# A change to a kernel

A Trainium2 kernel in raw Bass. Each change is traced through the code before it is run; then its result is given, and at the end why.

## The inputs

From the reference program:

~~~python
kernel_name = 'mk_gps_d2_gnn_r8_18c931'
~~~

The reference program's inputs, by name, type and shape:

~~~text
x: float32 [6250, 256]
src: int32 [100000]
dst: int32 [100000]
edge_weight: float32 [100000]
L0_gnn_W_l: float32 [256, 256]
L0_gnn_b_l: float32 [256]
L0_gnn_W_r: float32 [256, 256]
L0_gnn_b_r: float32 [256]
L0_gnn_att: float32 [8, 32]
L0_gnn_bias: float32 [256]
L0_mix_Wq: float32 [256, 256]
L0_mix_bq: float32 [256]
L0_mix_Wk: float32 [256, 256]
L0_mix_bk: float32 [256]
L0_mix_Wv: float32 [256, 256]
L0_mix_bv: float32 [256]
L0_mix_Wfc: float32 [256, 256]
L0_mix_bfc: float32 [256]
L0_ffn_Wg: float32 [256, 8]
L0_ffn_bg: float32 [8]
L0_ffn_W1: float32 [8, 256, 512]
L0_ffn_b1: float32 [8, 512]
L0_ffn_W2: float32 [8, 512, 256]
L0_ffn_b2: float32 [8, 256]
L1_gnn_W1: float32 [256, 64]
L1_gnn_b1: float32 [64]
L1_gnn_W2: float32 [64, 256]
L1_gnn_b2: float32 [256]
L1_mix_w_qkv: float32 [256, 768]
L1_mix_b_qkv: float32 [768]
L1_mix_kln_g: float32 [32]
L1_mix_kln_b: float32 [32]
L1_mix_vln_g: float32 [32]
L1_mix_vln_b: float32 [32]
L1_mix_w1: float32 [256, 256]
L1_mix_b1: float32 [256]
L1_mix_w2: float32 [256, 256]
L1_mix_b2: float32 [256]
L1_ffn_gate_w: float32 [256, 8]
L1_ffn_gate_b: float32 [8]
L1_ffn_w1: float32 [8, 256, 1024]
L1_ffn_b1: float32 [8, 1024]
L1_ffn_w2: float32 [8, 1024, 256]
L1_ffn_b2: float32 [8, 256]
~~~

## The kernel

This version passes the check below. Parts that the changes do not touch are left out, as marked.

~~~python
from contextlib import ExitStack
import numpy as np
import concourse.bass as bass
from concourse import mybir
ALU = mybir.AluOpType
ACT = mybir.ActivationFunctionType
AX = mybir.AxisListType
F32 = mybir.dt.float32
BF16 = mybir.dt.bfloat16
I32 = mybir.dt.int32
U32 = mybir.dt.uint32
P = 128
N = 6250
D = 256
# ... lines 15 to 17 left out
KC = D // P
# ... lines 19 to 23 left out
GS = 8
# ... lines 25 to 41 left out
MH = 64
NE = 8
# ... lines 44 to 48 left out
CT = (CAP + P - 1) // P
FMAX = 3.4028234e38
REG = NP + P
RW = 2 * D + 2
TW = D + 2
assert NS % CH == 0 and LAST < P and NB % 7 == 0
assert GS == 8 and RING % GS == 0 and 2 * NB * NE <= NS and 2 * NB * MH + RING * MH <= 2 * CL and TG == 2 * NB and NG > TG
class Chain:
    def __init__(self, eng, sem):
        self.eng, self.sem, self.base, self.n, self.first = eng, sem, 0, 0, 0
    def did(self, ins):
        ins.then_inc(self.sem, 1)
        self.n += 1
    def sync(self):
        self.eng.wait_ge(self.sem, self.base + self.n)
    def begin(self, per):
        self.first, self.per, self.n = self.base + self.n, per, 0
    def at(self, k):
        self.base, self.n = self.first + k * self.per, 0
# ... lines 68 to 70 left out
def pipeline(eng, count, unroll, *stages):
    stages = [(stage + (count,))[0:3] for stage in stages]
    most = max(lag for lag, _, _ in stages)
    def emit(k):
        for lag, work, n in stages:
            if 0 <= k - lag < n:
                work(k - lag, (k - lag) % unroll, (k - lag) // unroll)
    first = -(-most // unroll) + 1
    last = min(n for _, _, n in stages) // unroll
    if last - first < 2:
        first = last = 0
    for k in range(first * unroll):
        emit(k)
    if last > first:
        with eng.Fori(first, last) as i:
            for j in range(unroll):
                for lag, work, _ in stages:
                    work(i * unroll + (j - lag), (j - lag) % unroll, i + (j - lag) // unroll)
    for k in range(last * unroll, count + most):
        emit(k)
# ... lines 91 to 98 left out
def edge_steps(nc, m, a):
    with ExitStack() as ctx:
# ... lines 101 to 143 left out
        turned, turnedback, chain = m.sem("es_turned"), m.sem("es_turnedback"), m.sem("es_chain")
# ... lines 145 to 149 left out
        with nc.Block() as block:
            @block.sync
            def _(sp):
                tiles = a["dst"][0:(NT - 1) * P].rearrange("(t e) -> e t", e=P)
                sp.dma_start(ends[:, 0, 0:NT - 1], tiles[0:1, :], allow_slow_non_contiguous=True).then_inc(endsin, 16)
                sp.dma_start(ends[:, 1, 0:NT - 1], tiles[P - 1:P, :], allow_slow_non_contiguous=True).then_inc(endsin, 16)
# ... lines 156 to 168 left out
                sp.dma_start(m.btab_d.rearrange("(j p) -> p j", p=P), bint[:, :], allow_slow_non_contiguous=True).then_inc(stored, 16)
# ... lines 170 to 172 left out
                sp.dma_start(m.stab_d.rearrange("(j p) -> p j", p=P), sint[:, :], allow_slow_non_contiguous=True).then_inc(stored, 16)
                sp.wait_ge(planned, 4)
                sp.dma_start(m.need_d.rearrange("(j p) -> p j", p=P), nint[:, :], allow_slow_non_contiguous=True).then_inc(stored, 16)
# ... lines 176 to 187 left out
            def _(pool):
                nc.gpsimd.memset(m.ident[:, :], 0.0).then_inc(identset, 1)
# ... lines 190 to 201 left out
                for j in range(SJ):
                    at = bass.IndirectOffsetOnAxis(ap=tidx[:, j:j + 1], axis=0)
# ... lines 204 to 342 left out
def load_projections(act, m, a):
# ... lines 344 to 347 left out
    for out, w in ((bl[:, 0:D], "L0_gnn_b_l"), (br[:, 0:D], "L0_gnn_b_r")):
        act.dma_start(out, a[w].partition_broadcast(P)).then_inc(m.weighted, 16)
    for out, w in ((bcol[:, 0, :], "L0_gnn_b_l"), (bcol[:, 1, :], "L0_gnn_b_r")):
        act.dma_start(out, a[w].rearrange("(c p) -> p c", p=P), allow_slow_non_contiguous=True).then_inc(m.weighted, 16)
    act.dma_start(attc[:, :], a["L0_gnn_att"].rearrange("h c -> (h c)").rearrange("(c p) -> p c", p=P), allow_slow_non_contiguous=True).then_inc(m.weighted, 16)
def project_nodes(nc, m, a):
    with ExitStack() as ctx:
# ... lines 355 to 368 left out
        xt_ps, xl_ps, xr_ps, gram_ps = bank[0:2], bank[2:4], bank[4:6], bank[6:8]
# ... lines 370 to 375 left out
        with nc.Block() as block:
            @block.sync
            def _(sp):
# ... lines 379 to 382 left out
                sp.dma_start(m.need, ends_of_groups, allow_slow_non_contiguous=True).then_inc(m.stored, 16)
# ... lines 384 to 406 left out
            def _(dve):
# ... lines 408 to 447 left out
                ins.then_inc(s["consts"], 1)
            @block.scalar
            def _(act):
                finish_stats(None, act, 1, nc, m, st, None, s["var"], s["std"])
                def evacuate(k, u, r):
                    act.wait_ge(s["xt_made"], k + 1)
# ... lines 454 to 456 left out
                    nc.scalar.copy(xt[:, u, :], xt_ps[u][:, 0:D]).then_inc(s["xt_ready"], 1)
                pipeline(act, NB, 2, (0, evacuate))
            @block.tensor
            def _(pe):
# ... lines 461 to 471 left out
                def turn(k, u, r):
# ... lines 473 to 477 left out
                    last.then_inc(s["xt_made"], 1)
# ... lines 479 to 487 left out
                def gram(k, u, r):
                    rows = LAST if isinstance(k, int) and k == NB - 1 else P
                    first, final = isinstance(k, int) and k == 0, isinstance(k, int) and k == NB - 1
# ... lines 491 to 496 left out
def score_edges(nc, m, a):
    with ExitStack() as ctx:
# ... lines 499 to 518 left out
        with nc.Block() as block:
# ... lines 520 to 587 left out
            def _(act):
                act.dma_start(attb[:, :], a["L0_gnn_att"].rearrange("h c -> (h c)").partition_broadcast(P)).then_inc(s["att_in"], 16)
# ... lines 590 to 600 left out
                for g in range(CH + late):
                    spread(g, g % 2, g // 2)
                    if g >= late:
                        c = g - late
                        act.dma_start(key[c * H:(c + 1) * H, :], kd[c].partition_broadcast(H)).then_inc(s["keys"], 16)
# ... lines 606 to 625 left out
def normalise_edges(nc, m, a):
    with ExitStack() as ctx:
# ... lines 628 to 635 left out
        s = {n: m.sem("ne_" + n) for n in "blank blanked w ln logw turned back cols rowps rows colps exps exped unturned done chain".split()}
# ... lines 637 to 649 left out
        with nc.Block() as block:
            @block.gpsimd
            def _(pool):
                nc.gpsimd.memset(blank[:, :, 0:RW - 1], 0.0).then_inc(s["blank"], 1)
                nc.gpsimd.memset(blank[:, :, RW - 1:RW], 1.0e6).then_inc(s["blank"], 1)
# ... lines 655 to 676 left out
            def _(sp):
# ... lines 678 to 681 left out
                sp.dma_start(bq[:, :], a["L0_mix_bq"].rearrange("(c p) -> p c", p=P), allow_slow_non_contiguous=True).then_inc(s["weights"], 16)
                sp.dma_start(m.fbias[:, :], a["L0_gnn_bias"].partition_broadcast(P)).then_inc(s["weights"], 16)
                sp.dma_start(bfc[:, :], a["L0_mix_bfc"].partition_broadcast(P)).then_inc(s["weights"], 16)
                sp.wait_ge(s["blank"], 2)
                slots = m.buf1_d.rearrange("(q p b) d -> q p b d", p=P, b=16)
                for q in range(NE * CT // 16):
                    sp.dma_start(slots[q], blank[:, :, :].to_broadcast([P, 16, RW])).then_inc(s["blanked"], 16)
# ... lines 689 to 853 left out
def aggregate_edges(nc, m, a):
    with ExitStack() as ctx:
# ... lines 856 to 863 left out
        s = {n: m.sem("ae_" + n) for n in "in0 in1 in2 in3 oh_apart oh_ready low_ready high_ready ex_ready summed added zeroed".split()}
# ... lines 865 to 945 left out
def of_block(t, k):
    return t[:, bass.ds(k, 1), :].rearrange("p a d -> p (a d)")
def expert_weights0(nc, m, ctx):
    FC = F0 // P
# ... lines 950 to 954 left out
    m.b2_0 = ctx.enter_context(nc.sbuf_tensor("b2_0", [P, NE, D], F32))
def expert_loads0(m, a):
    part = lambda c: slice(c * P, (c + 1) * P)
    first = [(m.w1_0[:, c, e * F0:(e + 1) * F0], a["L0_ffn_W1"][e, part(c), :]) for c in range(KC) for e in range(NE)]
    second = [(m.w2_0[c][:, e * D:(e + 1) * D], a["L0_ffn_W2"][e, part(c), :]) for c in range(F0 // P) for e in range(NE)]
    biases = [(m.b1_0[:, e, :], a["L0_ffn_b1"][e].partition_broadcast(P)) for e in range(NE)]
    return first + second + biases
def attend_and_route0(nc, m, a):
    with ExitStack() as ctx:
# ... lines 964 to 967 left out
        RX = 7
        rden = sb("rden", [P, NB, H])
        xs3, xm3 = sb("xs", [P, 3, D]), sb("xm", [P, 3, D])
# ... lines 971 to 983 left out
        xs = [xs3[:, u, :] for u in range(3)] + [m.b2_0[:, u, :] for u in range(4)]
        xm = [xm3[:, u, :] for u in range(3)] + [m.b2_0[:, 4 + u, :] for u in range(4)]
        bank = [ctx.enter_context(nc.psum_tensor(f"ar_bank{i}", [P, 512], F32)) for i in range(8)]
        s = {n: m.sem("ar_" + n) for n in ("weights masks sqrt_in sqrt chain divided biased mixed res_ready stat var std "
                                           "xn_ready xt_made xt_ready g_made g_back counted totals t_ready f_ready slots sent0 sent1 "
                                           "experts biases ended blanked").split()}
        x_in, xm_in = [m.sem(f"ar_x{u}") for u in range(RX)], [m.sem(f"ar_xm{u}") for u in range(RX)]
# ... lines 991 to 999 left out
        with nc.Block() as block:
            @block.sync
            def _(sp):
                for k in range(NB):
# ... lines 1004 to 1007 left out
                    sp.dma_start(xs[k % RX][0:n, :], a["x"][k * P:k * P + n, :]).then_inc(x_in[k % RX], 16)
                    if k == 2:
                        sp.dma_start(wg[:, :, :], a["L0_ffn_Wg"].rearrange("(c p) n -> p c n", p=P)).then_inc(s["weights"], 16)
                        sp.dma_start(bg[:, :], a["L0_ffn_bg"].partition_broadcast(P)).then_inc(s["weights"], 16)
                sp.wait_ge(s["mixed"], NB)
                for e in range(NE):
                    sp.dma_start(m.b2_0[:, e, :], a["L0_ffn_b2"][e].partition_broadcast(P)).then_inc(s["biases"], 16)
# ... lines 1015 to 1022 left out
                sp.wait_ge(s["biases"], 16 * NE)
# ... lines 1024 to 1056 left out
            def _(dve):
# ... lines 1058 to 1066 left out
                def divide(k):
                    x = rows_of(k).rearrange("p (h c) -> p h c", h=H)
                    V.tensor_tensor(x, x, rden[:, k, :].unsqueeze(2).to_broadcast([P, H, HC]), ALU.mult).then_inc(s["divided"], 1)
# ... lines 1070 to 1117 left out
                def choose(g):
                    present = wide(valid[:, G * g:G * g + G])
                    dve.wait_ge(s["g_made"], G * (g + 1))
                    V.tensor_tensor(score[:, :, :], gates(g), bg[:, :].unsqueeze(1).to_broadcast([P, G, NE]), ALU.add).then_inc(s["g_back"], 1)
# ... lines 1122 to 1134 left out
                def place(g):
# ... lines 1136 to 1156 left out
                    V.tensor_tensor(m.slots[:, :, G * g:G * g + G], sf[:, :, :],
                                    absent[:, G * g:G * g + G].unsqueeze(1).to_broadcast([P, 2, G]), ALU.add).then_inc(s["slots"], 1)
# ... lines 1159 to 1221 left out
            def _(act):
# ... lines 1223 to 1225 left out
                def normal_turned(k):
                    act.wait_ge(s["xt_made"], k + 1)
# ... lines 1228 to 1243 left out
            def _(pe):
                def mix(k):
# ... lines 1246 to 1250 left out
                    pe.wait_ge(x_in[k % RX], 16 * (k // RX + 1))
                    nc.tensor.matmul(bank[k % 3][:, 0:D], m.ident[:, :], xs[k % RX], start=False, stop=True).then_inc(s["mixed"], 1)
                def turn_normal(k):
# ... lines 1254 to 1259 left out
                    last.then_inc(s["xt_made"], 1)
# ... lines 1261 to 1288 left out
def experts0(nc, m, a):
    with ExitStack() as ctx:
        def sb(name, shape, dt=F32):
            return ctx.enter_context(nc.sbuf_tensor("e0_" + name, shape, dt))
        FC = F0 // P
        w1, b1, w2, b2 = m.w1_0, m.b1_0, m.w2_0, m.b2_0
        xs, xt = sb("xs", [P, 2, TW]), sb("xt", [P, 2, D])
        which, idx = sb("which", [P, T0]), sb("idx", [P, T0], U32)
# ... lines 1297 to 1299 left out
        xt_ps, h_ps, ht_ps, y_ps = bank[0:2], bank[2:4], bank[4:6], bank[6:8]
        s = {n: m.sem("e0_" + n) for n in ("x0 x1 y0 y1 xt_made xt_ready h_made hb_ready hg_ready ht_made ht_ready "
                                           "y_made y_ready chosen indexed issued").split()}
        x_in, y_out = [s["x0"], s["x1"]], [s["y0"], s["y1"]]
        with nc.Block() as block:
            @block.sync
            def _(sp):
                row = []
                def load(j, u, r):
                    if at_least(j, 2):
                        sp.wait_ge(s["xt_made"], j - 1)
                        sp.wait_ge(s["indexed"], j - 1)
                    if u == 0:
                        row[:] = rows_at(nc, m, mybir.EngineType.SP, j, 2)
                    sp.dma_start(xs[:, u, :], m.buf0_d[bass.ds(row[u], P), :]).then_inc(x_in[u], 16)
                pipeline(sp, T0, 2, (0, load))
            @block.vector
            def _(dve):
                V = nc.vector
                def index(j, u, r):
                    dve.wait_ge(x_in[u], 16 * (r + 1))
                    V.tensor_scalar(which[:, bass.ds(j, 1)], xs[:, u, TW - 1:TW], m.erow[:, bass.ds(j, 1)], float(NP),
                                    ALU.not_equal, ALU.mult).then_inc(s["chosen"], 1)
                    dve.wait_ge(s["chosen"], j + 1)
                    V.tensor_tensor(idx[:, bass.ds(j, 1)], which[:, bass.ds(j, 1)], xs[:, u, TW - 2:TW - 1], ALU.add).then_inc(s["indexed"], 1)
                bias1_e = []
                def bias1(j, u, r):
# ... lines 1327 to 1332 left out
                    V.tensor_tensor(hb[:, :], h_ps[u][:, :], of_block(b1, e), ALU.add).then_inc(s["hb_ready"], 1)
                def turned(j, u, r):
                    dve.wait_ge(s["ht_made"], j + 1)
                    if at_least(j, 2):
                        dve.wait_ge(s["y_made"], j - 1)
                    V.tensor_copy(ht[:, u, :], ht_ps[u][:, :]).then_inc(s["ht_ready"], 1)
                bias2_e = []
                def bias2(j, u, r):
# ... lines 1341 to 1343 left out
                    dve.wait_ge(s["y_made"], j + 1)
                    if at_least(j, 2):
                        dve.wait_ge(y_out[u], 16 * r)
                    V.tensor_tensor(y[:, u, :], y_ps[u][:, 0:D], of_block(b2, e), ALU.add).then_inc(s["y_ready"], 1)
                pipeline(dve, T0, 2, (0, index), (2, bias1), (3, turned), (4, bias2))
            @block.gpsimd
            def _(pool):
                for j in range(T0):
                    pool.wait_ge(s["indexed"], j + 1)
                    pool.sem_inc(s["issued"], 1)
                    pool.wait_ge(s["y_ready"], j + 1)
                    nc.gpsimd.indirect_dma_start(m.y0_d, bass.IndirectOffsetOnAxis(ap=idx[:, j:j + 1], axis=0), y[:, j % 2, :], None,
                                                 bounds_check=2 * NP - 1, oob_is_err=False).then_inc(y_out[j % 2], 16)
                for u in range(2):
                    pool.wait_ge(y_out[u], 16 * T0 // 2)
            @block.scalar
            def _(act):
                def evacuate(j, u, r):
                    act.wait_ge(s["xt_made"], j + 1)
                    if at_least(j, 2):
                        act.wait_ge(s["h_made"], j - 1)
                    nc.scalar.copy(xt[:, u, :], xt_ps[u][:, 0:D]).then_inc(s["xt_ready"], 1)
# ... lines 1366 to 1372 left out
            def _(pe):
                def turn(j, u, r):
                    pe.wait_ge(x_in[u], 16 * (r + 1))
# ... lines 1376 to 1379 left out
                    last.then_inc(s["xt_made"], 1)
# ... lines 1381 to 1400 left out
                def down(j, u, r):
# ... lines 1402 to 1405 left out
                    if at_least(j, 2):
                        pe.wait_ge(s["y_ready"], j - 1)
# ... lines 1408 to 1410 left out
                    last.then_inc(s["y_made"], 1)
                pipeline(pe, T0, 2, (0, turn), (2, up), (4, down), (3, turn_h))
def combine_and_project(nc, m, a):
    with ExitStack() as ctx:
# ... lines 1415 to 1422 left out
        s = {n: m.sem("cp_" + n) for n in ("y0 y1 used stat chain weights var std xn_ready xt_made xt_ready "
# ... lines 1424 to 1427 left out
        with nc.Block() as block:
# ... lines 1429 to 1447 left out
            def _(dve):
# ... lines 1449 to 1451 left out
                def combine(g, u, r):
# ... lines 1453 to 1478 left out
                    for i in range(G):
                        k = g * G + i
                        if at_least(g, 1):
                            dve.wait_ge(s["xt_made"], k - (G - 1))
                        V.tensor_scalar(xn[:, i, :], of_block(m.acc, k)[:, 0:D], m.mean[:, bass.ds(k, 1)],
                                        m.rstd[:, bass.ds(k, 1)], ALU.subtract, ALU.mult).then_inc(s["xn_ready"], 1)
                def scale(g, u, r):
                    dve.wait_ge(s["h_made"], G * (g + 1))
                    V.tensor_tensor(m.table[:, bass.ds(g * G, G), :], bank[4 + u][:, 0:G * MH].rearrange("p (b n) -> p b n", n=MH),
                                    m.dinv[:, bass.ds(g * G, G)].unsqueeze(2).to_broadcast([P, G, MH]), ALU.mult).then_inc(s["t_ready"], 1)
                pipeline(dve, NGR, 2, (0, combine), (1, scale))
            @block.scalar
            def _(act):
                def finish(g, u, r):
                    act.wait_ge(s["var"], g + 1)
                    nc.scalar.activation(group(m.tmp1, g), group(m.tmp0, g), ACT.Sqrt).then_inc(s["std"], 1)
                    for i in range(G):
                        k = g * G + i
                        act.wait_ge(s["xt_made"], k + 1)
# ... lines 1498 to 1504 left out
            def _(pe):
                def turn(g, i):
# ... lines 1507 to 1512 left out
                    last.then_inc(s["xt_made"], 1)
# ... lines 1514 to 1529 left out
                pipeline(pe, NGR, 2, (0, work))
def convolve(nc, m, a, which):
    with ExitStack() as ctx:
# ... lines 1533 to 1539 left out
        s = {n: m.sem(f"v{which}_" + n) for n in "in0 in1 tiles_in oh_ready summed added started xt_in weights".split()}
# ... lines 1541 to 1543 left out
        if which == 0:
# ... lines 1545 to 1550 left out
            s.update({n: m.sem("v0_" + n) for n in ("chain centred kv_made kvb_ready squared summed16 var_ready std_ready rstd_ready "
                                                    "kn_ready kv_used scaled biased table stored sums_out").split()})
            mixed = s["kv_made"]
        else:
            w2, b2 = sb("w2", [P, KC, D]), sb("b2", [P, D])
            ht, xb = sb("ht", [P, KC, P]), sb("xb", [P, D])
            wqt, w1 = sb("wqt", [P, KC, D]), sb("w1", [P, KC, D])
            bq, b1 = sb("bq", [P, KC]), sb("b1", [P, KC])
# ... lines 1559 to 1562 left out
            s.update({n: m.sem("v1_" + n) for n in ("ht_made ht_ready out_made xn_ready xb_ready mixed res_ready "
                                                    "fold_in chain kvt t_made t_back m2_made folded").split()})
            mixed = s["ht_made"]
        with nc.Block() as block:
            @block.gpsimd
            def _(pool):
                for g in range(TG):
                    if g >= 2:
                        pool.wait_ge(landed[g % 2], 16 * GS * (g // 2))
                        pool.sem_inc(s["tiles_in"], 1)
# ... lines 1573 to 1577 left out
                for g in (TG - 2, TG - 1):
                    pool.wait_ge(landed[g % 2], 16 * (GS * (g // 2) + min(GS, NT - g * GS)))
                    pool.sem_inc(s["tiles_in"], 1)
            @block.sync
            def _(sp):
                if which == 0:
                    w = a["L1_mix_w_qkv"].rearrange("(c p) (h t d) -> c t p h d", p=P, h=H, t=3)
                    b = a["L1_mix_b_qkv"].rearrange("(h t d) -> t h d", h=H, t=3)
                    for t in range(2):
                        for c in range(KC):
                            sp.dma_start(wkv[:, c, t, :, :], w[c, 1 + t]).then_inc(s["weights"], 16)
                        sp.dma_start(bkv[:, t, :, :], b[1 + t].partition_broadcast(P)).then_inc(s["weights"], 16)
                    sp.dma_start(b1row[:, :], a["L1_gnn_b1"].partition_broadcast(P)).then_inc(s["weights"], 16)
                else:
                    for out, v in ((kg[:, :], a["L1_mix_kln_g"].partition_broadcast(P)), (kb[:, :], a["L1_mix_kln_b"].partition_broadcast(P)),
# ... lines 1593 to 1595 left out
                    for h in range(P // HC):
                        o = slice(h * HC, (h + 1) * HC)
                        for out, v in ((vg, "L1_mix_vln_g"), (vb, "L1_mix_vln_b")):
                            sp.dma_start(out[o, :], a[v].rearrange("(p c) -> p c", c=1), allow_slow_non_contiguous=True).then_inc(s["fold_in"], 16)
                    sp.dma_start(b1[:, :], a["L1_mix_b1"].rearrange("(c p) -> p c", p=P), allow_slow_non_contiguous=True).then_inc(s["fold_in"], 16)
                    for h in range(H):
                        p0 = h * HC % P
                        sp.dma_start(bq[p0:p0 + HC, h * HC // P:h * HC // P + 1],
                                     a["L1_mix_b_qkv"][3 * h * HC:(3 * h + 1) * HC].rearrange("(p c) -> p c", c=1),
                                     allow_slow_non_contiguous=True).then_inc(s["fold_in"], 16)
                    sp.dma_start(w2[:, :, :], a["L1_mix_w2"].rearrange("(c p) n -> p c n", p=P)).then_inc(s["weights"], 16)
                    sp.dma_start(b2[:, :], a["L1_mix_b2"].partition_broadcast(P)).then_inc(s["weights"], 16)
# ... lines 1608 to 1611 left out
                pipeline(sp, NB, 1, (0, load))
# ... lines 1613 to 1618 left out
            def _(dve):
# ... lines 1620 to 1623 left out
                if which == 0:
                    c = Chain(dve, s["chain"])
                    dve.wait_ge(s["weights"], 16 * (2 * (KC + 1) + 1))
                    for w, mean in [(wkv[:, q], wmean[:, q]) for q in range(KC)] + [(bkv, bmean)]:
                        for t in range(2):
                            c.did(V.tensor_reduce(mean[:, t, :], w[:, t, :, :], AX.X, ALU.add))
                            c.sync()
                            c.did(V.scalar_tensor_tensor(w[:, t, :, :], mean[:, t, :].unsqueeze(2).to_broadcast([P, H, HC]),
# ... lines 1632 to 1634 left out
                def one_hot(g, u):
                    if at_least(g, 2):
                        dve.wait_ge(s["summed"], g - 1)
                    V.tensor_tensor(oh[:, u, :, :], iota.unsqueeze(1).to_broadcast([P, GS, P]),
                                    m.dl[:, bass.ds(g * GS, GS)].unsqueeze(2).to_broadcast([P, GS, P]),
                                    ALU.is_equal).then_inc(s["oh_ready"], 1)
                def add(g, u):
                    dve.wait_ge(s["summed"], g + 1)
                    blocks = blocks_of(nc, m, mybir.EngineType.DVE, g * GS, GS)
                    for k in range(GS):
# ... lines 1645 to 1647 left out
                        V.tensor_tensor(of_block(m.agg, blocks[k]), of_block(m.agg, blocks[k]), bank[u][:, k * MH:(k + 1) * MH],
# ... lines 1649 to 1656 left out
                def scale(k, u, r):
# ... lines 1658 to 1663 left out
                    wide = rstd[:, :, :].unsqueeze(3).to_broadcast([P, 2, H, HC])
                    V.tensor_tensor(kn[:, :, 0:P].rearrange("p c (h d) -> p c h d", d=HC),
                                    kvb[:, 0, :, :].rearrange("p (c h) d -> p c h d", c=KC),
                                    rstd[:, 0, :].rearrange("p (c h) -> p c h", c=KC).unsqueeze(3).to_broadcast([P, KC, H // KC, HC]),
# ... lines 1668 to 1676 left out
                def normalise(k, u, r):
                    if at_least(k, 1):
                        dve.wait_ge(s["res_ready"], k)
                    V.tensor_scalar(xb[:, :], of_block(m.acc, k)[:, 0:D], m.mean[:, bass.ds(k, 1)], m.rstd[:, bass.ds(k, 1)],
                                    ALU.subtract, ALU.mult).then_inc(s["xn_ready"], 1)
                    dve.wait_ge(s["xn_ready"], k + 1)
                    V.tensor_tensor(xb[:, :], xb[:, :], b2[:, :], ALU.add).then_inc(s["xb_ready"], 1)
                def finish(k, u, r):
# ... lines 1685 to 1688 left out
                    res = of_block(m.acc, k)[:, 0:D]
                    V.tensor_tensor(res, res, xb[:, :], ALU.add).then_inc(s["res_ready"], 1)
                def refresh():
                    dve.wait_ge(s["added"], NS)
                    part = lambda t, c: t[:, 7 * c:7 * c + 7, :]
                    dinv = lambda c: m.dinv[:, 7 * c:7 * c + 7].unsqueeze(2).to_broadcast([P, 7, MH])
                    n = NB // 7
                    for c in range(n + 2):
                        if c < n:
                            V.tensor_tensor(part(m.agg, c), part(m.agg, c), dinv(c), ALU.mult).then_inc(s["scaled"], 1)
                        if 0 <= c - 1 < n:
                            dve.wait_ge(s["scaled"], c)
                            V.tensor_tensor(part(m.agg, c - 1), part(m.agg, c - 1), b1row[:, :].unsqueeze(1).to_broadcast([P, 7, MH]),
# ... lines 1702 to 1706 left out
                def fold():
                    c = Chain(dve, s["chain"])
                    wide = lambda row: row[:, :].unsqueeze(1).to_broadcast([P, P // HC, HC])
# ... lines 1710 to 1728 left out
                    V.tensor_tensor(m.c2[:, :], b1[:, :], bank[7][:, 0:KC], ALU.add).then_inc(s["folded"], 1)
                conv = ((0, lambda k, u, r: one_hot(2 * k, 0)), (1, lambda k, u, r: add(2 * k + 1, 1)),
                        (0, lambda k, u, r: one_hot(2 * k + 1, 1)), (0, lambda k, u, r: add(2 * k, 0)))
                if which == 0:
                    pipeline(dve, NR, 1, conv[0], conv[1], (1, variance, NB), conv[2], conv[3], (1, scale, NB), (0, add_bias, NB))
                    refresh()
                else:
                    fold()
                    dve.wait_ge(s["weights"], 32)
                    pipeline(dve, NR, 1, conv[0], conv[1], (1, normalise, NB), conv[2], conv[3], (1, finish, NB))
            @block.scalar
            def _(act):
# ... lines 1741 to 1757 left out
                if which == 0:
                    pipeline(act, NB, 1, (1, root), (0, square))
# ... lines 1760 to 1764 left out
                else:
                    act.wait_ge(s["folded"], 2)
                    pipeline(act, NB, 1, (0, gelu))
            @block.tensor
            def _(pe):
                def total(g, u):
# ... lines 1771 to 1774 left out
                    at = slots_of(nc, m, mybir.EngineType.PE, g * GS, GS)
                    pe.wait_ge(s["tiles_in"], tiles)
                    for k in range(GS):
                        last = nc.tensor.matmul(bank[u][:, k * MH:(k + 1) * MH], oh[:, u, k, :], of_block(rows, at[k]),
# ... lines 1779 to 1788 left out
                def sum_kv(k, u, r):
                    rows_ = LAST if isinstance(k, int) and k == NB - 1 else P
                    first, final = isinstance(k, int) and k == 0, isinstance(k, int) and k == NB - 1
                    pe.wait_ge(s["kn_ready"], 2 * k + 2)
                    for q in range(KC):
                        nc.tensor.matmul(bank[4 + q][:, 0:P + 1], vn[0:rows_, q * P:(q + 1) * P], kn[0:rows_, q, :],
                                         start=first, stop=final)
                        last = nc.tensor.matmul(bank[6 + q][:, 0:P], m.ones[0:rows_, :], kn[0:rows_, q, 0:P],
                                                start=first, stop=final)
# ... lines 1798 to 1815 left out
                if which == 0:
                    pe.wait_ge(s["centred"], 1)
                    pipeline(pe, NR, 1, even, (2, sum_kv, NB), (0, project, NB), odd)
                else:
# ... lines 1820 to 1835 left out
                    pipeline(pe, NR, 1, even, (1, down, NB), (0, up, NB), odd)
def finish_and_route1(nc, m, a):
    with ExitStack() as ctx:
# ... lines 1839 to 1844 left out
        xt, disp = sb("xt", [P, 4, D]), sb("disp", [P, 2, G, RW])
# ... lines 1846 to 1852 left out
        s = {n: m.sem("fr_" + n) for n in ("weights masks ones u_ready ut_made ut_ready made res_ready stat chain var std xn_ready "
                                           "xt_made xt_ready g_made g_back l_in exped counted totals t_ready p_ready r_ready slots "
                                           "sent0 sent1 experts res_out").split()}
# ... lines 1856 to 1864 left out
        with nc.Block() as block:
            @block.sync
            def _(sp):
# ... lines 1868 to 1871 left out
                sp.dma_start(bg[:, :], a["L1_ffn_gate_b"].partition_broadcast(P)).then_inc(s["weights"], 16)
                for g in range(NGR):
                    b0, b1 = G * g, min(G * g + G, NB - 1)
                    sp.wait_ge(s["res_ready"], G * (g + 1))
                    sp.dma_start(m.out[b0 * P:b1 * P, :].rearrange("(b p) d -> p b d", p=P), m.acc[:, b0:b1, 0:D]).then_inc(s["res_out"], 16)
# ... lines 1877 to 1879 left out
            def _(pool):
# ... lines 1881 to 1898 left out
                for g in range(NGR):
# ... lines 1900 to 1903 left out
                    for i in range(G):
                        k = G * g + i
                        nc.gpsimd.indirect_dma_start(m.buf1_d, bass.IndirectOffsetOnAxis(ap=m.slots[:, 0, k:k + 1], axis=0),
                                                     disp[:, g % 2, i, :], None, bounds_check=m.buf1_d.shape[0] - 1,
# ... lines 1908 to 1911 left out
            def _(dve):
                c = Chain(dve, s["chain"])
# ... lines 1914 to 1942 left out
                def normalise(g):
# ... lines 1944 to 1948 left out
                    V.tensor_copy(disp[:, g % 2, :, RW - 1], token[:, part]).then_inc(s["t_ready"], 1)
# ... lines 1950 to 1954 left out
                def choose(g):
                    part = slice(G * g, G * g + G)
                    wide = lambda t: t[:, :].unsqueeze(2).to_broadcast([P, G, NE])
                    e8 = m.e8[:, :].unsqueeze(1).to_broadcast([P, G, NE])
                    dve.wait_ge(s["g_made"], G * (g + 1))
                    V.tensor_tensor(score[:, :, :], gates(g), bg[:, :].unsqueeze(1).to_broadcast([P, G, NE]), ALU.add).then_inc(s["g_back"], 1)
# ... lines 1961 to 1972 left out
                    V.tensor_tensor(mask[:, :, :], mask[:, :, :], valid[:, part].unsqueeze(2).to_broadcast([P, G, NE]), ALU.mult)\
                        .then_inc(s["counted"], 1)
                def place(g):
# ... lines 1976 to 1990 left out
                    c.did(V.tensor_tensor(over[:, :, :], slot[:, :, :], limit[:, :].unsqueeze(1).to_broadcast([P, G, NE]), ALU.is_ge))
# ... lines 1992 to 2003 left out
                    V.tensor_copy(disp[:, g % 2, :, RW - 2], m.prob[:, part]).then_inc(s["p_ready"], 1)
# ... lines 2005 to 2025 left out
            def _(act):
# ... lines 2027 to 2034 left out
                def normal_turned(k):
                    act.wait_ge(s["xt_made"], k + 1)
# ... lines 2037 to 2064 left out
            def _(pe):
                def turn(k):
# ... lines 2067 to 2069 left out
                    nc.tensor.matmul(bank[k % 2][:, 0:P], us[:, k % 4, :], m.ident[:, :], start=True, stop=True).then_inc(s["ut_made"], 1)
# ... lines 2071 to 2075 left out
                def turn_normal(k):
# ... lines 2077 to 2079 left out
                    for q in range(KC):
                        last = nc.tensor.transpose(bank[4 + k % 2][:, q * P:(q + 1) * P],
                                                   disp[:, k // G % 2, k % G, q * P:(q + 1) * P], m.ident[:, :])
                    last.then_inc(s["xt_made"], 1)
# ... lines 2084 to 2107 left out
                    if g >= 1:
                        gate(G * g - 1)
                        pe.wait_ge(s["counted"], g)
                        if g >= 3:
                            pe.wait_ge(s["slots"], g - 2)
                        flat = mask[:, :, :].rearrange("p b e -> p (b e)")
                        nc.tensor.matmul(ranks(g - 1), tri[:, :], flat, start=True, stop=True)
                        nc.tensor.matmul(totals(g - 1), m.ones[:, :], flat, start=True, stop=True).then_inc(s["totals"], 1)
def weights1(m):
    W, at = KC * F1, NB * MH
    return (m.big0[:, at:at + 2 * W].rearrange("p (u c f) -> p u c f", u=2, c=KC),
            m.big0[:, at + 2 * W:at + 4 * W].rearrange("p (u f d) -> p u f d", u=2, d=D))
def load_expert_weights1(eng, m, a, u, e, loaded):
    w1, w2 = weights1(m)
    eng.dma_start(w1[:, u, :, :], a["L1_ffn_w1"][bass.ds(e, 1)].rearrange("a (c p) f -> p (a c) f", p=P)).then_inc(loaded, 16)
    eng.dma_start(w2[:, u, :, :], a["L1_ffn_w2"][bass.ds(e, 1)].rearrange("a (f p) d -> p (a f) d", p=P)).then_inc(loaded, 16)
def experts1(nc, m, a):
    with ExitStack() as ctx:
        def sb(name, shape, dt=F32):
            return ctx.enter_context(nc.sbuf_tensor("e1_" + name, shape, dt))
        FC, UT = F1 // P, CT // 2
        UR = UT * P
        used = (UR, CAP - UR)
        NU = 2 * NE
        w1, w2 = weights1(m)
        b1, b2 = sb("b1", [P, NE, FC]), sb("b2", [P, NE, D])
        b1e = sb("b1e", [P, 2, FC])
        room = [m.ex[:, i * UT * RW:(i + 1) * UT * RW] for i in range(3)] + [m.big0[:, 0:UT * RW]]
        xs, xt = [one.rearrange("p (t d) -> p t d", d=RW) for one in room], sb("xt", [P, KC, UR])
        ht, y = sb("ht", [P, FC, UR]), sb("y", [P, 2, UT, D])
        idx = sb("idx", [P, 2, UT], U32)
        consts, bad = sb("consts", [P, 3]), sb("bad", [P, 3, UT, D], mybir.dt.uint8)
# ... lines 2140 to 2158 stand in the diff
                        sp.wait_ge(s["down"], j - 2)
                        load_expert_weights1(sp, m, a, u, e, w_in[u])
                pipeline(sp, NU, 4, (0, load))
            @block.gpsimd
            def _(pool):
                def scatter(j, v, r):
# ... lines 2165 to 2176 stand in the diff
            def _(dve):
                V = nc.vector
                def turned(j, v, r):
                    dve.wait_ge(s["xt_made"], j + 1)
                    if at_least(j, 1):
                        dve.wait_ge(s["h_made"], FC * j)
                    if v % 2 == 0:
                        if at_least(j, 4):
                            dve.wait_ge(s["h_ready"], FC * (j - 2))
# ... lines 2186 to 2192 stand in the diff
                    for t in range(UT):
                        dve.wait_ge(s["y_made"], UT * j + t + 1)
                        V.tensor_tensor(y[:, u, t, :], y_ps[(UT * v + t) % 2][:, 0:D], of_block(b2, e), ALU.add).then_inc(s["y_ready"], 1)
                    V.tensor_copy(idx[:, u, :], xs[v][:, :, RW - 1]).then_inc(s["indexed"], 1)
                    dve.wait_ge(s["y_ready"], UT * (j + 1))
                    c.at(j)
                    yu = y[:, u, :, :]
                    c.did(V.tensor_tensor(yu, yu, xs[v][:, :, 2 * D].unsqueeze(2).to_broadcast([P, UT, D]), ALU.mult))
                    c.sync()
                    c.did(V.tensor_tensor(bad[:, 0], yu, yu, ALU.not_equal))
                    c.did(V.tensor_scalar(bad[:, 1], yu, FMAX, None, ALU.is_gt))
                    c.did(V.tensor_scalar(bad[:, 2], yu, -FMAX, None, ALU.is_lt))
                    for i in range(3):
                        c.sync()
                        dve.sem_inc(s["issued"], 1)
                        c.did(V.copy_predicated(yu, bad[:, i], consts[:, i:i + 1].unsqueeze(2).to_broadcast([P, UT, D])))
                    c.sync()
                    V.tensor_tensor(yu, xs[v][:, :, D:2 * D], yu, ALU.add).then_inc(s["finished"], 1)
                c = Chain(dve, s["chain"])
                for i, v in enumerate((0.0, 10000.0, -10000.0)):
# ... lines 2213 to 2219 stand in the diff
                def relu(j, v, r):
                    if at_least(j, 1):
                        act.wait_ge(s["down"], j)
                    act.wait_ge(s["xt_ready"], KC * (j + 1))
                    for f in range(FC):
                        act.wait_ge(s["h_made"], FC * j + f + 1)
                        nc.scalar.activation(ht[:, f, 0:used[v % 2]], h_ps[f % 2][:, 0:used[v % 2]], ACT.Relu,
                                             bias=b1e[:, v // 2, f:f + 1]).then_inc(s["h_ready"], 1)
                pipeline(act, NU, 4, (0, relu))
# ... lines 2229 to 2235 stand in the diff
                        for t in range(UT):
                            last = nc.tensor.transpose(xt_ps[q][:, t * P:(t + 1) * P], xs[v][:, t, q * P:(q + 1) * P], m.ident[:, :])
                    last.then_inc(s["xt_made"], 1)
                def up(j, v, r):
                    u, n = v // 2, used[v % 2]
                    if v % 2 == 0 and at_least(j, 4):
                        pe.wait_ge(w_in[u], 32 * r)
                    pe.wait_ge(s["xt_ready"], KC * (j + 1))
                    for f in range(FC):
                        if f >= 2 or at_least(j, 1):
                            pe.wait_ge(s["h_ready"], FC * j + f - 1)
                        for q in range(KC):
                            last = nc.tensor.matmul(h_ps[f % 2][:, 0:n], w1[:, u, q, f * P:(f + 1) * P], xt[:, q, 0:n],
                                                    start=(q == 0), stop=(q == KC - 1))
                        last.then_inc(s["h_made"], 1)
                def down(j, v, r):
                    u = v // 2
                    pe.wait_ge(s["h_ready"], FC * (j + 1))
                    for t in range(UT):
                        if t >= 2 or at_least(j, 1):
                            pe.wait_ge(s["y_ready"], UT * j + t - 1)
                        for f in range(FC):
                            last = nc.tensor.matmul(y_ps[(UT * v + t) % 2][:, 0:D], ht[:, f, t * P:(t + 1) * P], w2[:, u, f, :],
                                                    start=(f == 0), stop=(f == FC - 1))
                        last.then_inc(s["y_made"], 1)
                    nc.tensor.transpose(xt_ps[0][0:1, 0:P], m.ident[:, 0:1], m.ident[:, :]).then_inc(s["down"], 1)
                pipeline(pe, NU, 4, (1, up), (0, turn), (1, down))
def memory(nc, ctx):
    m = Chip()
    def sb(name, shape, dt=F32):
        return ctx.enter_context(nc.sbuf_tensor(name, shape, dt))
    def dram(name, shape, dt=F32):
        return nc.dram_tensor(name, shape, dt).ap()
# ... lines 2269 to 2277 left out
    m.ident, m.iota, m.ones = sb("ident", [P, P]), sb("iota", [P, P]), sb("ones", [P, P])
# ... lines 2279 to 2287 left out
    m.buf1_d = dram("buf1_d", [NE * CT * P, RW])
# ... lines 2289 to 2354 left out
~~~

## The check

Each version is built for the chip and then run in the instruction-level simulator with its race detector on. The run must end, and the outputs must be finite and agree with the reference within bounds. A version can fail by a data race, a semaphore race, a deadlock, NaN or inf, wrong values, a read of memory that it has not written, or a refusal by the build. The simulator fills memory that was never written with NaN and refuses most reads of bytes that still belong to an earlier tile.

## Change 1, to the kernel above

~~~diff
--- before.py
+++ after.py
@@ -2140,19 +2140,23 @@
         bank = [ctx.enter_context(nc.psum_tensor(f"e1_bank{i}", [P, 512], F32)) for i in range(8)]
         xt_ps, h_ps, y_ps = bank[0:2], bank[2:5], bank[5:8]
         s = {n: m.sem("e1_" + n) for n in ("biases w0 w1 x0 x1 x2 x3 y0 y1 xt_made xt_ready h_made h_ready down "
-                                           "y_made y_ready indexed finished issued chain").split()}
+                                           "y_made y_ready indexed finished issued chain first0 first1 first2 first3 tile_ready").split()}
         w_in, y_out = [s["w0"], s["w1"]], [s["y0"], s["y1"]]
         x_in = [s[f"x{u}"] for u in range(4)]
         with nc.Block() as block:
             @block.sync
             def _(sp):
-                sp.dma_start(b1[:, :, :], a["L1_ffn_b1"].rearrange("e (f p) -> p e f", p=P), allow_slow_non_contiguous=True)\
-                    .then_inc(s["biases"], 16)
-                sp.dma_start(b2[:, :, :].rearrange("p e f -> p (e f)"), a["L1_ffn_b2"].rearrange("e f -> (e f)").partition_broadcast(P))\
-                    .then_inc(s["biases"], 16)
                 def load(j, v, r):
                     if at_least(j, 4):
                         sp.wait_ge(s["finished"], j - 3)
+                    if isinstance(j, int) and j == 0:
+                        for t in range(UT):
+                            sp.dma_start(xs[v][:, t, :], m.buf1_d[t * P:(t + 1) * P, :]).then_inc(s[f"first{t}"], 16)
+                        sp.dma_start(b1[:, :, :], a["L1_ffn_b1"].rearrange("e (f p) -> p e f", p=P), allow_slow_non_contiguous=True)\
+                            .then_inc(s["biases"], 16)
+                        for e in range(NE):
+                            sp.dma_start(b2[:, e, :], a["L1_ffn_b2"][e].partition_broadcast(P)).then_inc(s["biases"], 16)
+                        return
                     sp.dma_start(xs[v], m.buf1_d[bass.ds(j * UR, UR), :].rearrange("(t p) d -> p t d", p=P)).then_inc(x_in[v], 16)
                     if v % 2 == 0 and at_least(j, 4):
                         u, e = v // 2, 2 * r + v // 2
@@ -2165,12 +2169,18 @@
                     u = v % 2
                     pool.wait_ge(s["indexed"], j + 1)
                     pool.sem_inc(s["issued"], 1)
-                    pool.wait_ge(s["finished"], j + 1)
-                    pool.sem_inc(s["issued"], 1)
+                    last = isinstance(j, int) and j == NU - 1
+                    if not last:
+                        pool.wait_ge(s["finished"], j + 1)
+                        pool.sem_inc(s["issued"], 1)
                     for t in range(UT):
+                        if last:
+                            pool.wait_ge(s["tile_ready"], t + 1)
                         nc.gpsimd.indirect_dma_start(m.out, bass.IndirectOffsetOnAxis(ap=idx[:, u, t:t + 1], axis=0),
                                                      y[:, u, t, :], None, bounds_check=N - 1, oob_is_err=False).then_inc(y_out[u], 16)
-                pipeline(pool, NU, 4, (0, scatter))
+                pipeline(pool, NU - 4, 4, (0, scatter))
+                for j in range(NU - 4, NU):
+                    scatter(j, j % 4, j // 4)
                 for u in range(2):
                     pool.wait_ge(y_out[u], 16 * UT * NU // 2)
             @block.vector
@@ -2186,7 +2196,30 @@
                         V.tensor_copy(b1e[:, v // 2, :], of_block(b1, 2 * r + v // 2))
                     for q in range(KC):
                         V.tensor_copy(xt[:, q, :], xt_ps[q][:, :]).then_inc(s["xt_ready"], 1)
+                def finish_by_tile(j, v, r):
+                    e, u = 2 * r + v // 2, v % 2
+                    dve.wait_ge(y_out[u], 16 * UT * (2 * r + v // 2))
+                    V.tensor_copy(idx[:, u, :], xs[v][:, :, RW - 1]).then_inc(s["indexed"], 1)
+                    for t in range(UT):
+                        yt = y[:, u, t, :]
+                        dve.wait_ge(s["y_made"], UT * j + t + 1)
+                        V.tensor_tensor(yt, y_ps[(UT * v + t) % 2][:, 0:D], of_block(b2, e), ALU.add).then_inc(s["y_ready"], 1)
+                        dve.wait_ge(s["y_ready"], UT * j + t + 1)
+                        c.did(V.tensor_tensor(yt, yt, xs[v][:, t, 2 * D:2 * D + 1].to_broadcast([P, D]), ALU.mult))
+                        c.sync()
+                        c.did(V.tensor_tensor(bad[:, 0, t, :], yt, yt, ALU.not_equal))
+                        c.did(V.tensor_scalar(bad[:, 1, t, :], yt, FMAX, None, ALU.is_gt))
+                        c.did(V.tensor_scalar(bad[:, 2, t, :], yt, -FMAX, None, ALU.is_lt))
+                        for i in range(3):
+                            c.sync()
+                            c.did(V.copy_predicated(yt, bad[:, i, t, :], consts[:, i:i + 1].to_broadcast([P, D])))
+                        c.sync()
+                        V.tensor_tensor(yt, xs[v][:, t, D:2 * D], yt, ALU.add).then_inc(s["tile_ready"], 1)
                 def finish(j, v, r):
+                    if isinstance(j, int) and j == NU - 1:
+                        c.at(j)
+                        finish_by_tile(j, v, r)
+                        return
                     e, u = 2 * r + v // 2, v % 2
                     if at_least(j, 2):
                         dve.wait_ge(y_out[u], 16 * UT * (2 * r + v // 2))
@@ -2213,7 +2246,7 @@
                     c.did(V.memset(consts[:, i:i + 1], v))
                 c.sync()
                 c.begin(7)
-                dve.wait_ge(s["biases"], 32)
+                dve.wait_ge(s["biases"], 16 * (NE + 1))
                 pipeline(dve, NU, 4, (0, turned), (1, finish))
             @block.scalar
             def _(act):
@@ -2229,7 +2262,14 @@
             @block.tensor
             def _(pe):
                 def turn(j, v, r):
-                    pe.wait_ge(x_in[v], 16 * (r + 1))
+                    if isinstance(j, int) and j == 0:
+                        for t in range(UT):
+                            pe.wait_ge(s[f"first{t}"], 16)
+                            for q in range(KC):
+                                last = nc.tensor.transpose(xt_ps[q][:, t * P:(t + 1) * P], xs[v][:, t, q * P:(q + 1) * P], m.ident[:, :])
+                        last.then_inc(s["xt_made"], 1)
+                        return
+                    pe.wait_ge(x_in[v], 16 * (r + 1) if v else 16 * r)
                     if at_least(j, 1):
                         pe.wait_ge(s["xt_ready"], KC * j)
                     for q in range(KC):
~~~

### Trace

1. The diff, hunk by hunk.
- Semaphores: five names are added, `first0` to `first3` and `tile_ready`.
- `load`: the bias DMAs move behind the token load of j = 0. That load is split into UT tile DMAs on `first{t}`, and b2 is loaded by NE DMAs on `biases`.
- `scatter`: the last j waits on `tile_ready` per tile instead of `finished`. The pipeline runs 12 trips, then four static calls follow. It touches `idx`, `y`, `y_out`, `m.out`.
- `finish`: j = NU-1 goes to the new `finish_by_tile` (`y`, `y_ps`, `bad`, `idx`, `xs`, `chain`, `y_ready`, `tile_ready`).
- DVE preamble: `biases` is awaited at 16*(NE+1).
- `turn`: j = 0 waits on `first{t}`; v = 0 otherwise waits for 16*r on `x_in[0]`.

2. Sizes. UT = CT//2. `xt_ps[q][:, t * P:(t + 1) * P]` lies in a bank of 512 columns, so UT <= 4 and `first0` to `first3` cover every t. CAP is in left-out lines; UT = 4 is used below. NE = 8, NU = 16. `m.sem` is left out, so how it draws on the semaphores cannot be counted. No SBUF or PSUM tensor is added.

3. Are the `isinstance(j, int)` branches reached?
- SP: most = 0, first = 1, last = 4. Trips 0 to 3 are static, so `load(0)` takes the branch.
- PE and DVE: most = 1, first = 2, last = 4, and 4-2 is not below 2. Trips 0 to 7 are static, so `turn(0)` takes the branch. The loop covers k = 8 to 15, with `finish` at 7 to 14. The tail is `range(16, 17)`, which emits `finish(15, 3, 3)` with an int.
- Pool: count 12, first = 1, last = 3, difference 2. Trips 0 to 3 are static, 4 to 11 are in the loop, the tail `range(12, 12)` is empty, and 12 to 15 follow statically. Every j is met once, in order, and `last` holds only at 15.

4. First load. `xs[v][:, t, :]` is [P, RW], as is `m.buf1_d[t * P:(t + 1) * P, :]`. The old pattern `(t p) d -> p t d` put row t*128+p at (p, t), so the bytes match. The early `return` skips the weight load, which needs `at_least(j, 4)`, so nothing is lost. Each `first{t}` has one DMA and is awaited at its full 16.

5. `x_in[0]` counts. It now gets loads 4, 8 and 12: 16, 32, 48. `turn` waits `16 * r`: 16 at j = 4, 32 at j = 8, 48 at j = 12. For v = 1 to 3 four loads meet `16 * (r + 1)`, up to 64. Can two loads in flight fill one count? `load(8)` waits `finished` >= 5. That follows `finish(4)`, which follows `turn(4)` and its full wait. Closed.

6. `turn(0)`. The loops are swapped to t outer, q inner. All eight transposes write disjoint column blocks of two banks. Does clearing has-written bits between blocks hurt? The Trainium skill's PSUM page says only bits are cleared, not data, and transposes packed into one bank are fine because nothing accumulates. `last` is t = 3, q = 1. The TensorE page states that matmuls complete in program order, so `xt_made` = 1 covers all eight. DVE gets xs[0] through that semaphore, after all four `first` waits. Closed.

7. Biases. The increments are one for b1 and eight for b2: 9*16 = 144 = 16*(8+1). DVE waits for the total before its first `turned`, so no partial count is trusted. `b2[:, e, :]` is [P, D] against one D-long row broadcast; the eight cover all of b2. ACT reads only `b1e`, after `xt_ready`, which follows the DVE copies. Does SP wait on anything before issuing them? `at_least(0, 4)` is false, so no cycle arises.

8. `finish_by_tile(15, 3, 3)`: e = 7, u = 1. Its `y_out[1]` wait is 16*4*7 = 448. Scatters 1, 3, 5, 7, 9, 11, 13 give 7*4*16 = 448, and nothing else can have been issued on it, as scatter 15 needs `indexed` 16. So y[:, 1] and idx[:, 1] are free. The `idx` copy precedes any `y_made` wait. Is xs[3] loaded? `turned(15)` stood earlier on DVE and waited `xt_made` >= 16, which follows PE's `x_in[3]` wait of 64. Closed.

9. PE against DVE at the last trip. `down(15)` waits `y_ready` >= 59, 60, 61, 62 for t = 0 to 3. `finish(14)` brings it to 60, so tiles 0 and 1 go. DVE waits `y_made` 61, adds, and `y_ready` becomes 61, which releases tile 2 into bank (12+2)%2 = 0 after that bank's read. DVE then finishes tile 0 without needing PE. Tiles 1 to 3 alternate likewise. No cycle, no bank shared at once.

10. Chain. `begin(7)` after three memsets gives first = 3; `c.at(15)` gives base 108, which is what trips 0 to 14 leave. Tile 0: multiply makes 109 and is awaited. This also covers the previous trip's reads of `bad`. The three comparisons make 112, awaited before the first predicated copy; copies make 113, 114, 115, each awaited. Tile 1 starts at n = 7, its sync waits 108+8, and so on to 136. No later `at` is called, so 28 instead of 7 disturbs nothing. The bias add is made visible by `wait_ge(s["y_ready"], UT * j + t + 1)`, at 61 for tile 0. The final add follows a sync on the third copy.

11. `dve.sem_inc(s["issued"], 1)` before each predicated copy is gone here. Does anything wait on `issued`? None of this function's lines do. The waits before these copies still stand as `c.sync()`, with an immediate value since j is an int. The Trainium skill does not say a predicated copy needs an instruction between it and a wait. The first-stage scatter also puts an immediate wait directly before `indirect_dma_start`, matching the new Pool form.

12. Operands. `yt`, `bad[:, i, t, :]` and `consts[:, i:i + 1].to_broadcast([P, D])` are all [P, D]; the gate column is [P, 1] broadcast to [P, D]. All are SBUF, starting at partition 0; only the bias add has one PSUM input, within the limit of one. Values follow the same order of operations as before.

13. Scatter 15. It waits `indexed` 16, then `tile_ready` 1 to 4, one per tile; `tile_ready` is incremented only after each tile's final add. Later tiles write other bytes of y and `bad`, and no instruction rewrites idx[:, 1]. Final counts are 8*4*16 = 512 on both `y_out`, the amount `16 * UT * NU // 2`.

14. Removed `finished` increment: it now ends at 15. `load(15)` needs 12 and `scatter(14)` needs 15; the only wait for 16 was removed. The marker transpose of `down(15)` writes xt_ps[0] after `turned(15)` has read it, since `y_ready` 61 comes later on DVE.

15. Weighing. No fault was found. The riskiest new access is the last scatter's per-tile read of `y[:, 1, t, :]` while DVE works on the next tile; `pool.wait_ge(s["tile_ready"], t + 1)` closes it. What stays open is the unseen semaphore allocation and the predicated copy directly behind a wait. The forecast is that the version passes.

Verdict before the run: it passes the check (chance of passing: 88 in 100).

### Result

The version passed the check. It also gave the right result on a Trainium2 chip.

## Why change 1 passed

A near version deadlocked:

~~~text
DeadlockException: Deadlock detected!
simulate(): machine quiescent with 5 timeline(s) still parked — deadlock:
  The program has branches, so an instruction said to be still to come may never run.
  Core 0: PL is stuck at I-25155 (EventSemaphore, just before kernel.py:2179): e1_finished (Sem117) is 15 and must be >= 16. Everything found on this core that adds to it has run; DVE I-25695 (TensorTensor, kernel.py:2241) is the last in program order.
  Core 0: SP is stuck at I-27029 (EventSemaphore): barrier_Pool_Activation_PE_DVE_SP_release (Sem97) is 0 and must be >= 1. PL I-27032 (EventSemaphore) would add 4, but comes 15 instructions after I-25155, where PL is stuck.
[cut]
~~~

From that version to this one:

~~~diff
--- before.py
+++ after.py
@@ -2179,5 +2179,7 @@
                         nc.gpsimd.indirect_dma_start(m.out, bass.IndirectOffsetOnAxis(ap=idx[:, u, t:t + 1], axis=0),
                                                      y[:, u, t, :], None, bounds_check=N - 1, oob_is_err=False).then_inc(y_out[u], 16)
-                pipeline(pool, NU, 4, (0, scatter))
+                pipeline(pool, NU - 4, 4, (0, scatter))
+                for j in range(NU - 4, NU):
+                    scatter(j, j % 4, j // 4)
                 for u in range(2):
                     pool.wait_ge(y_out[u], 16 * UT * NU // 2)
~~~

The place most easily broken is `last = isinstance(j, int) and j == NU - 1` in `scatter`. DVE's final trip increments `tile_ready` and returns from `finish` before it could raise `finished`, so `finished` ends at 15. Pool must therefore take its `last` branch for j = 15, and it can only do so if j is a Python int there.

On DVE, `pipeline` has a largest lag of 1. Its loop emits `finish` for 7 to 14, and the static tail emits `finish(15, 3, 3)`. On Pool the lag is 0. With `pipeline(pool, NU, 4, (0, scatter))`, first = 1 and last = 4, so j = 4 to 15 all lie in the loop and the tail `range(16, 16)` is empty. j is then symbolic, `last` is False, and Pool waits for `finished` >= 16. The near run says this: PL stuck with `e1_finished` at 15, "must be >= 16", and everything found that adds to it has run. SP is parked at a barrier whose release Pool would give.

With `NU - 4` the loop covers 4 to 11, and `for j in range(NU - 4, NU):` emits 12 to 15 with int j. Scatter 15 then waits for `tile_ready` 1 to 4, which DVE supplies. The deciding rule comes from the code: both engines must specialise the same trip.

The trace in hindsight. The forecast was right. Step 3 decided it: it ran `pipeline` for each engine and found that j = 15 reaches both `finish` and `scatter` as an int. Step 14 closed the other half, with `finished` ending at 15 and no wait for 16 left. UT = 4 was taken while CAP is left out; the copy of `xt_ps[q][:, :]`, 512 wide, into `xt[:, q, :]`, UR wide, confirms it. The result settles the two open doubts of step 15 for this kernel: the semaphores could be allocated, and the predicated copy directly behind a wait ran in the simulator and gave the right result on the chip.

To carry over. When a special case for one trip is chosen by `isinstance(j, int)` and replaces a semaphore increment on one engine, work out `pipeline`'s first, last and tail for every engine that waits on it, since a stage of lag 0 may leave the last trip inside the loop.
